# A change to a kernel

A Trainium2 kernel in raw Bass. Each change is traced through the code before it is run; then its result is given, and at the end why.

## The inputs

From the reference program:

~~~python
kernel_name = 'mk_gnn_preln_d4_gnn_r8_54a30b'
~~~

The reference program's inputs, by name, type and shape:

~~~text
x: float32 [6250, 128]
src: int32 [200000]
dst: int32 [200000]
edge_attr_32: float32 [200000, 32]
edge_attr_50: float32 [200000, 50]
edge_weight: float32 [200000]
node_vec1: float32 [6250, 1]
L0_gnn_W1: float32 [128, 128]
L0_gnn_W2: float32 [128, 128]
L0_gnn_w_ih: float32 [384, 256]
L0_gnn_w_hh: float32 [384, 128]
L0_gnn_b_ih: float32 [384]
L0_gnn_b_hh: float32 [384]
L1_gnn_W1: float32 [128, 128]
L1_gnn_b1: float32 [128]
L1_gnn_g1: float32 [128]
L1_gnn_bt1: float32 [128]
L1_gnn_W2: float32 [128, 128]
L1_gnn_b2: float32 [128]
L1_gnn_g2: float32 [128]
L1_gnn_bt2: float32 [128]
L2_gnn_We1: float32 [288, 256]
L2_gnn_be1: float32 [256]
L2_gnn_We2: float32 [256, 128]
L2_gnn_be2: float32 [128]
L2_gnn_g_msg: float32 [128]
L2_gnn_b_msg: float32 [128]
L2_gnn_Wn1: float32 [256, 256]
L2_gnn_bn1: float32 [256]
L2_gnn_Wn2: float32 [256, 128]
L2_gnn_bn2: float32 [128]
L2_gnn_g_node: float32 [128]
L2_gnn_b_node: float32 [128]
L3_gnn_mlp_w1: float32 [128, 50]
L3_gnn_mlp_b1: float32 [128]
L3_gnn_mlp_w2: float32 [128, 128]
L3_gnn_mlp_b2: float32 [128]
L3_gnn_lin1_w: float32 [128, 128]
L3_gnn_lin2_w: float32 [128, 128]
L3_gnn_lin2_b: float32 [128]
~~~

## The kernel

This version passes the check below. Parts that the changes do not touch are left out, as marked.

~~~python
from contextlib import ExitStack
import numpy as np
import concourse.bass as bass
from concourse import mybir
F32 = mybir.dt.float32
I32 = mybir.dt.int32
BF16 = mybir.dt.bfloat16
ALU = mybir.AluOpType
ACT = mybir.ActivationFunctionType
AX_X = mybir.AxisListType.X
P = 128
N = 6250
# ... lines 13 to 15 left out
BUCKETS = -(-N // P)
# ... lines 17 to 37 left out
GRP = 2
HALF = P // GRP
GROUPS = BUCKETS * P // GRP
KEYS = BUCKETS * GRP
NBATCH = -(-(ET + GROUPS - 1) // HALF)
CELLS = NBATCH * HALF
LG = CELLS // P
LP = 4
RING = 6
CP = 8
CB = HALF // CP
NOH = 4
NOH0 = 2
CQ = CP // 2
HALVES = HALF // CQ
TG = 3
# ... lines 54 to 64 left out
TGS = -(-BUCKETS // TG)
# ... lines 66 to 70 left out
def over_quads(eng, *steps):
    def turn(i, b):
        for step, lag in steps:
            at = i + (b - lag) // NB
            if not isinstance(at, int) or 0 <= at < NI:
# ... lines 76 to 85 left out
        self.sem, self.names = sem, names.split()
# ... lines 87 to 92 left out
def build(nc, a, out_x):
    es = ExitStack()
    def sb(name, shape, dt=F32, ctx=None):
        return (ctx or es).enter_context(nc.sbuf_tensor(name, shape, dt))
# ... lines 97 to 99 left out
    def sem(name):
        stage_sems.append(nc.alloc_semaphore(name))
        return stage_sems[-1]
# ... lines 103 to 121 left out
    adj_save = dram("adj_save", (NBATCH, P, HALF * KEYS), BF16)
    with es:
# ... lines 124 to 126 left out
        iota = numbers[:, 0:P]
# ... lines 128 to 153 left out
        def stage_lists(key_tab, lo_tab, w_tab, rel_tab, dst_tab, first_row):
            NL = 2 * TK + RK
            columns = (range(0, TK), range(TK, 2 * TK), range(2 * TK, NL))
            with ExitStack() as ctx:
# ... lines 158 to 185 left out
                slots = sb("l_slots", [LG, 2, GRP, HALF], F32, ctx)
                rels = sb("l_rels", [LG, 2, GRP, HALF], F32, ctx)
# ... lines 188 to 194 left out
                loaded, x_in, consts, vec = sem("l_loaded"), sem("l_x_in"), sem("l_consts"), sem("l_vec")
# ... lines 196 to 209 left out
                with nc.Block() as block:
# ... lines 211 to 240 left out
                    def _(g):
                        g.iota(numbers[:, :], [[1, GRP * P]], 0, 0, allow_small_or_imprecise_dtypes=True).then_inc(consts, 1)
                        for at in columns:
                            g.iota(tno[:, at.start:at.stop], [[P, len(at)]], 0, 1, allow_small_or_imprecise_dtypes=True).then_inc(consts, 1)
                        g.iota(number[:, :], [[1, P]], 0, P, allow_small_or_imprecise_dtypes=True).then_inc(consts, 1)
                        g.memset(ident[:, :], 0.0).then_inc(consts, 1)
                        g.memset(earlier[:, :], 1.0).then_inc(consts, 1)
                        g.wait_ge(consts, 7)
                        g.affine_select(out=ident[:, :], in_=ident[:, :], compare_op=ALU.not_equal, fill=1.0, base=0,
                                        pattern=[[-1, P]], channel_multiplier=1).then_inc(consts, 1)
                        g.affine_select(out=earlier[:, :], in_=earlier[:, :], compare_op=ALU.is_gt, fill=0.0, base=0,
                                        pattern=[[1, LG]], channel_multiplier=-1).then_inc(consts, 1)
                        g.memset(one[:, :], 1.0).then_inc(consts, 1)
                        g.wait_ge(tiles_known, 1)
                        for k, (which, g0, m) in enumerate(groups):
                            if k >= RING:
                                g.wait_ge(turned, before[k - RING + 1])
                            if which == 2:
                                at = 2 * LG + g0
                                g.indirect_dma_start(ends[:, k % RING, :, :, :].rearrange("p j k e -> p (j k e)"), None,
                                                     a["edge_ends"].rearrange("(r q) w -> r (q w)", q=RQ),
                                                     bass.IndirectOffsetOnAxis(ap=tix_i[:, at:at + 1], axis=0)).then_inc(ends_in[k % RING], 16)
                                continue
                            for j in range(m):
                                at = which * LG + g0 + j
                                g.indirect_dma_start(ends[:, k % RING, j, :, :].rearrange("p k e -> p (k e)"), None, a["edge_ends"],
                                                     bass.IndirectOffsetOnAxis(ap=tix_i[:, at:at + 1], axis=0)).then_inc(ends_in[k % RING], 16)
# ... lines 268 to 270 left out
                    def _(v):
# ... lines 272 to 284 left out
                        v.wait_ge(consts, 10)
# ... lines 286 to 293 left out
                        for k, (oh, w) in enumerate(((ohg, LG), (ohr, P))):
                            v.tensor_tensor(oh[:, :, :], part[:, k, :].unsqueeze(2).to_broadcast([P, NL, w]),
                                            numbers[:, 0:w].unsqueeze(1).to_broadcast([P, NL, w]), ALU.is_equal).then_inc(oh_made, 1)
# ... lines 297 to 345 left out
                        for k, (which, g0, m) in enumerate(groups):
# ... lines 347 to 368 left out
                            v.tensor_scalar(here[:, 0, 0:m, :], rel[:, 0:m, :], 0.0, None, ALU.is_equal)
                            then(v.tensor_scalar(here[:, 1, 0:m, :], rel[:, 0:m, :], 1.0, None, ALU.is_equal))
# ... lines 371 to 376 left out
                    def _(pe):
# ... lines 378 to 382 left out
                        pe.wait_ge(consts, 10)
# ... lines 384 to 405 left out
                    def _(s):
                        s.wait_ge(small_turned, 1)
                        s.copy(rel_tab[:, :, :].rearrange("p k g -> p (k g)"), ps_small[:, 0:2 * LG])
                        s.copy(dst_tab[:, :, :].rearrange("p k g -> p (k g)"), ps_small[:, 2 * LG:4 * LG])
# ... lines 410 to 414 left out
                        for k, (which, g0, m) in enumerate(groups):
                            for j in range(m):
# ... lines 417 to 419 left out
                                if which == 1:
                                    s.copy(edge_tab[:, :, cols], pt[at % 4][:, 0:3 * P].rearrange("p (k t) -> p k t", k=3)).then_inc(taken, 1)
                                    continue
                                if which == 2:
# ... lines 424 to 426 left out
                                    s.copy(run_tab[:, 0, here_n, j], pt[at % 4][:, 0:P])
                                    s.copy(run_tab[:, 1:3, here_n, j].bitcast(F32), pt[at % 4][:, P:3 * P].rearrange("p (k t) -> p k t", k=2)).then_inc(taken, 1)
                                    continue
                                s.copy(key_tab[:, cols], pt[at % 4][:, 0:P])
                                s.copy(lo_tab[:, cols], pt[at % 4][:, P:2 * P])
                                s.copy(w_tab[:, cols], pt[at % 4][:, 2 * P:3 * P]).then_inc(taken, 1)
        def buckets_of(eng, n):
            word = eng.value_load(bucket_row[0:1, bass.ds(n, 1)], min_val=0, max_val=(1 << 28) - 1)
# ... lines 435 to 469 left out
        def first_bucket(eng, row, n):
            return eng.value_load(row[0:1, bass.ds(n, 1)], min_val=0, max_val=NT - GRP)
        def place_hot(v, oh, rel_tab, g, k):
            return v.tensor_scalar(oh[:, k, :], numbers[:, :], rel_tab[:, k, bass.ds(g, 1)], None, ALU.is_equal)
        def rev_in_x():
            return x.rearrange("p t d -> p (t d)")[:, 0:(NT - 1) * (D + 1)].rearrange("p (t d) -> p t d", t=NT - 1)
        def run_bucket(eng, n, e):
            word = eng.value_load(run_row[0:1, bass.ds(RPB // 2 * n + e // 2, 1)], min_val=0, max_val=(1 << 14) - 1)
            return nc.s_assert_within(eng.snap((word >> (7 * (e % 2))) & 127), 0, BUCKETS - 1,
                                      skip_runtime_bounds_check_because="buckets are held to this range when the words are made")
        def stage_gru_sums(fwd, key_tab, lo_tab, w_tab, dst_tab):
            with ExitStack() as ctx:
                A = sb("g_A", [P, 2, KEYS, HALF], F32, ctx)
                AT = sb("g_AT", [P, 2, TG * P], F32, ctx)
                koh = sb("g_koh", [P, 2, 2, KEYS, CQ], BF16, ctx)
                kw = sb("g_kw", [P, NOH0, CP, KEYS], F32, ctx)
                loh = sb("g_loh", [P, NOH0, CP, P], F32, ctx)
                number = sb("g_number", [P, KEYS, CQ], BF16, ctx)
                hrow = sb("g_hrow", [P, 2, D + 1], F32, ctx)
                runs = sb("g_runs", [P, 2, 3, RD], I32, ctx)
                G = sb("g_G", [P, GR, RQ, D + 1], F32, ctx)
                Gw = sb("g_Gw", [P, 2, RQ, D + 2], F32, ctx)
                roh = sb("g_roh", [P, 2, RQ, P], F32, ctx)
                rev = rev_in_x()
                ps_cell = [ps(f"g_ps_cell{k}", ctx) for k in range(2)]
                ps_turn = [ps(f"g_ps_turn{k}", ctx) for k in range(2)]
                ps_rev = [ps(f"g_ps_rev{k}", ctx) for k in range(2)]
                ps_run = [ps(f"g_ps_run{k}", ctx) for k in range(2)]
# ... lines 498 to 503 stand in the diff
                def known(n):
                    return not isinstance(n, int) or 0 <= n < NBATCH
                def reversed_at(s):
                    return [(-2, TGS - 2), (-2, TGS - 1)] if s == 0 else [(-1, s - 1)]
                def tiles_of(k):
                    return range(TG * k, min(TG * (k + 1), BUCKETS))
                def over_bodies(eng, body):
                    over_batches(eng, body, peeled=2)
                    for bb in range(2):
                        body(NBATCH // 2, bb)
                with nc.Block() as block:
                    @block.sync
                    def _(sp):
                        def load(i, bb):
                            n = 2 * i + bb
                            if not (isinstance(n, int) and n < 2):
                                sp.wait_ge(weighted, RPB * (n - 1))
                            sp.dma_start(runs[:, bb, :, :], run_save[:, :, bass.ds(n * RD, RD)]).then_inc(runs_in[bb], 16)
                        over_batches(sp, load)
                    @block.gpsimd
# ... lines 524 to 529 stand in the diff
                            g.wait_ge(runs_in[n % 2], 16 * (n // 2 + 1))
                            for e in range(RPB):
                                m = RPB * n + e
                                if m >= GR:
                                    g.wait_ge(weighted, m - GR + 1)
                                for q in range(RQ):
                                    g.indirect_dma_start(G[:, e % GR, q, 0:D], None, table,
                                                         bass.IndirectOffsetOnAxis(ap=runs[:, n % 2, 0, RQ * e + q:RQ * e + q + 1], axis=0)
                                                         ).then_inc(rows_in[e % GR], 16)
                                if e == RPB - GR:
                                    if n >= 2:
                                        g.wait_ge(rev_made, TGS * (n - 1))
                                    g.indirect_dma_start(hrow[:, n % 2, 0:D], None, table,
                                                         bass.IndirectOffsetOnAxis(ap=dst_tab[:, n % 2, n // 2:n // 2 + 1], axis=0)
                                                         ).then_inc(gathered[n % 2], 16)
                        for b in range(2):
                            g.wait_ge(gathered[b], 16 * (NBATCH // 2))
                    @block.vector
                    def _(v):
                        v.memset(rev[:, :, :], 0.0).then_inc(rev_added, 2)
# ... lines 550 to 556 stand in the diff
                                if not known(m):
                                    continue
                                at = tiles_of(k)
                                v.wait_ge(rev_made, TGS * m + k + 1)
                                if not (isinstance(m, int) and m == 0):
                                    v.wait_ge(rev_added, TGS * (m - 1) + k + 3)
                                v.tensor_tensor(rev[:, at.start:at.stop, :], rev[:, at.start:at.stop, :],
                                                ps_rev[(back + n_parity[0] + k) % 2][:, 0:len(at) * (D + 1)].rearrange("p (t d) -> p t d", t=len(at)),
                                                ALU.add).then_inc(rev_added, 1)
                        n_parity = [0]
                        def add_run(n, s):
                            if s not in ADD_AT:
                                return
                            back, e = ADD_AT[s]
                            if not known(n + back):
                                return
                            m = RPB * (n + back) + e
                            at = bass.ds(run_bucket(v, n + back, e), 1)
                            v.wait_ge(run_made, m + 1)
# ... lines 576 to 593 stand in the diff
                            for cc in range(CB):
                                n_then, s = (n, 2 * cc - 4) if cc >= 2 else (n - 1, 2 * cc + HALVES - 4)
                                n_parity[0] = bb if cc >= 2 else 1 - bb
# ... lines 597 to 609 stand in the diff
                                s.wait_ge(runs_in[bb], 16 * (i + 1))
                            if not (isinstance(m, int) and m < 2):
                                s.wait_ge(run_made, m - 1)
                            for q in range(RQ):
                                last = s.activation(roh[:, e % 2, q, :], iota, ACT.Abs, bias=runs[:, bb, 1, RQ * e + q:RQ * e + q + 1].bitcast(F32), scale=-1.0)
                            last.then_inc(away, 1)
                            s.wait_ge(away, m + 1)
                            s.activation(roh[:, e % 2, :, :], roh[:, e % 2, :, :], ACT.Relu, bias=1.0, scale=-1.0)
                        def weigh_run(n, bb, e):
# ... lines 619 to 623 left out
                        def body(i, bb):
                            n = 2 * i + bb
                            for q in range(HALVES):
                                if known(n):
                                    s.wait_ge(built, HALVES * n + q + 1 + 2 * NOH0)
                                    if q == 0 and known(n - 2):
                                        s.wait_ge(applied, n - 1)
                                    s.copy(A[:, bb, :, q * CQ:(q + 1) * CQ], ps_cell[q % 2][:, 0:CQ * KEYS].rearrange("p (c k) -> p k c", k=KEYS)).then_inc(evacd, 1)
                                m = n - 1
                                if known(m):
                                    for k in (q,) if q < HALVES - 1 else (q, q + 1):
                                        g = TGS * m + k
                                        w = len(tiles_of(k)) * P
                                        b = (1 - bb + k) % 2
                                        s.wait_ge(turned, g + 1)
                                        if not (isinstance(g, int) and g < 2):
# ... lines 640 to 645 stand in the diff
                                        weigh_run(n, bb, SCALE_AT[q])
                        over_bodies(s, body)
                    @block.tensor
                    def _(pe):
                        pe.sem_inc(built, 2 * NOH0)
                        pe.sem_inc(evacd, 2)
                        pe.sem_inc(at_ready, 2)
                        def make_cells(n, q):
                            g = HALVES * n + q
                            if q % 2 == 0:
                                pe.wait_ge(oh_ready, CB * n + q // 2 + 1)
                            pe.wait_ge(evacd, g + 1)
                            for r in range(CQ):
                                b, cell = q // 2 % NOH0, q % 2 * CQ + r
                                last = pe.matmul(ps_cell[q % 2][:, r * KEYS:(r + 1) * KEYS], loh[:, b, cell, :], kw[:, b, cell, :], start=True, stop=True)
# ... lines 661 to 671 left out
                        def turn(m, b, k):
# ... lines 673 to 676 left out
                            for t, hi in enumerate(tiles_of(k)):
                                last = pe.transpose(ps_turn[(b + k) % 2][:, t * P:(t + 1) * P],
                                                    A[:, b, GRP * hi:GRP * (hi + 1), :].rearrange("p j c -> p (j c)"), ident[:, :])
                            last.then_inc(turned, 1)
                        def sum_run(n, e):
                            m = RPB * n + e
                            pe.wait_ge(weighted, m + 1)
                            if not (isinstance(m, int) and m < 2):
# ... lines 685 to 688 left out
                        def body(i, bb):
                            n = 2 * i + bb
                            for q in range(HALVES):
                                if known(n):
                                    make_cells(n, q)
                                for back, k in reversed_at(q):
                                    if known(n + back):
                                        backward(n + back, (bb + back) % 2, i - 1 if back == -2 or bb == 0 else i, k)
                                if known(n - 1):
# ... lines 698 to 701 left out
                                if known(n) and q in RUN_AT:
                                    sum_run(n, RUN_AT[q])
                        over_bodies(pe, body)
        def chunk(c):
            return bass.ds(c * CT, CT)
        def spread(ap):
            return ap.unsqueeze(2).to_broadcast([P, CT, D])
        def across(ap):
            return ap.unsqueeze(1).to_broadcast([P, CT, D])
# ... lines 711 to 715 left out
        def stage_gru_nodes(fwd):
            with ExitStack() as ctx:
# ... lines 718 to 733 left out
                ps_turn = [ps(f"u_ps_turn{k}", ctx) for k in range(3)]
# ... lines 735 to 750 left out
                with nc.Block() as block:
# ... lines 752 to 764 left out
                    def _(pe):
                        def turn(c):
# ... lines 767 to 770 left out
                            for k in range(3):
                                for t in range(count(c)):
                                    rows = nodes[:, c % 2, k, t, :] if k < 2 else hin[:, CT * c + t, :]
                                    last = pe.transpose(ps_turn[k][:, t * P:(t + 1) * P], rows, ident[:, :])
# ... lines 775 to 813 left out
                    def _(v):
                        def means(c):
                            if c >= 2:
                                v.wait_ge(turned, c - 1)
                            for k, rows in enumerate((fwd, rev)):
                                v.tensor_tensor(nodes[:, c % 2, k, 0:count(c), :], rows[:, tiles_in(c), 0:D],
                                                inv[:, k, tiles_in(c)].unsqueeze(2).to_broadcast([P, count(c), D]), ALU.mult).then_inc(means_ready, 1)
# ... lines 821 to 889 left out
                    def _(s):
                        def take(c):
# ... lines 892 to 895 left out
                            for k in range(3):
                                last = s.copy(fm[:, c % 2, k, 0:cols(c)], ps_turn[k][:, 0:cols(c)])
# ... lines 898 to 915 left out
        def stage_cf_table(h):
            with ExitStack() as ctx:
# ... lines 918 to 920 left out
                ps_turn = [ps(f"t3_ps_turn{k}", ctx) for k in range(2)]
# ... lines 922 to 928 left out
                with nc.Block() as block:
# ... lines 930 to 938 left out
                    def _(pe):
                        def turn(c):
                            if c >= 2:
                                pe.wait_ge(fm_ready, c - 1)
                            for t in range(count(c)):
                                last = pe.transpose(ps_turn[c % 2][:, t * P:(t + 1) * P], h[:, QT * c + t, 0:D], ident[:, :])
# ... lines 945 to 957 left out
                    def _(s):
                        for c in range(NQ):
# ... lines 960 to 962 left out
                            s.copy(fm[:, c % 2, 0:cols(c)], ps_turn[c % 2][:, 0:cols(c)]).then_inc(fm_ready, 1)
# ... lines 964 to 970 left out
        def stage_gcn_rows(name, acc, parts, w_name, dis, h=None, y=None, bn=None):
            with ExitStack() as ctx:
# ... lines 973 to 976 left out
                ps_turn = [ps(f"{name}_ps_turn{k}", ctx) for k in range(2)]
# ... lines 978 to 985 left out
                with nc.Block() as block:
# ... lines 987 to 991 left out
                    def _(pe):
                        pe.wait_ge(loaded, 16)
                        def turn(c):
                            if c >= 2:
                                pe.wait_ge(fm_ready, c - 1)
                            for t in range(CT):
                                last = pe.transpose(ps_turn[c % 2][:, t * P:(t + 1) * P], h[:, c * CT + t, 0:D], ident[:, :])
# ... lines 999 to 1030 left out
                    def _(s):
                        for n in range(NCH + 3):
                            if n < NCH:
                                if n >= 2:
                                    s.wait_ge(product, n - 1)
                                if h is not None:
                                    s.wait_ge(turned, n + 1)
                                    s.copy(fm[:, n % 2, :], ps_turn[n % 2][:, :]).then_inc(fm_ready, 1)
# ... lines 1039 to 1041 left out
                            if 0 <= c < NCH:
                                s.wait_ge(scaled, c + 1)
                                s.copy(parts[:, at(c), 0, :], acc[:, at(c), :]).then_inc(part1, 1)
                            c = n - 2
                            if 0 <= c < NCH:
                                s.wait_ge(rest1, c + 1)
                                s.copy(parts[:, at(c), 1, :], rest[:, c % 2, 0:many(c), :]).then_inc(part2, 1)
                            c = n - 3
                            if c >= 0:
                                s.wait_ge(rest2, c + 1)
                                s.copy(parts[:, at(c), 2, :], last_rest[:, c % 2, 0:many(c), :])
        def stage_adj_sums(name, acc, parts, rel_tab, first_row, key_tab, lo_tab):
            with ExitStack() as ctx:
                A = sb(f"{name}_A", [P, 2, KEYS, HALF], BF16, ctx)
                koh = sb(f"{name}_koh", [P, NOH, 2, KEYS, CP // 2], BF16, ctx)
                loh = sb(f"{name}_loh", [P, NOH, 2, P, CP // 2], BF16, ctx)
                number = sb(f"{name}_number", [P, P, CP // 2], BF16, ctx)
# ... lines 1059 to 1063 left out
                numbered, oh_ready, built = sem(f"{name}_numbered"), sem(f"{name}_oh_ready"), sem(f"{name}_built")
# ... lines 1065 to 1067 left out
                with nc.Block() as block:
                    @block.gpsimd
                    def _(g):
                        g.iota(number[:, :, :], [[1, P], [0, CP // 2]], 0, 0, allow_small_or_imprecise_dtypes=True).then_inc(numbered, 1)
                    @block.sync
                    def _(sp):
                        def store(i, bb):
                            sp.wait_ge(evacd, CB * (2 * i + bb + 1) + 2)
                            sp.dma_start(adj_save[bass.ds(2 * i + bb, 1)].rearrange("o p k -> p (o k)"),
# ... lines 1077 to 1081 left out
                    def _(v):
# ... lines 1083 to 1088 left out
                        def add_up(i, bb):
                            n = 2 * i + bb
                            at = bass.ds(first_bucket(v, first_row, n), GRP)
# ... lines 1092 to 1095 left out
                        def one_hots(i, bb):
                            n = 2 * i + bb
                            for cc in range(CB):
                                c = CB * n + cc
                                b = cc % NOH
                                v.wait_ge(built, c + 1)
                                for tab, oh, k0, many in ((lo_tab, loh, 0, P), (key_tab, koh, 1, KEYS)):
                                    last = v.tensor_tensor(
                                        oh[:, b, :, :, :],
                                        tab[:, bass.ds(c * CP, CP)].rearrange("p (u r) -> p u r", u=2).unsqueeze(2).to_broadcast([P, 2, many, CP // 2]),
                                        number[:, k0:k0 + many, :].unsqueeze(1).to_broadcast([P, 2, many, CP // 2]), ALU.is_equal)
                                last.then_inc(oh_ready, 1)
                                if cc == 2 and not (isinstance(n, int) and n < 3):
                                    add_up(i - 1 - (1 - bb), 1 - bb)
                                if cc == 3 and not (isinstance(n, int) and n < 2):
                                    reduce(i - 1, bb)
                        v.sem_inc(added, 1)
                        over_batches(v, one_hots, peeled=2)
# ... lines 1114 to 1118 left out
                    def _(s):
                        def take_cells(i, bb):
                            n = 2 * i + bb
                            for cc in range(CB):
                                c = CB * n + cc
                                s.wait_ge(built, c + 1 + NOH)
                                if cc == 0 and not (isinstance(n, int) and n < 2):
                                    s.wait_ge(applied, n - 1)
                                    s.wait_ge(stored[bb], 16 * i)
                                for u in range(2):
                                    c0 = cc * CP + u * (CP // 2)
                                    last = s.copy(A[:, bb, :, c0:c0 + CP // 2],
                                                  ps_cell[cc % 2][u][:, 0:CP // 2 * KEYS].rearrange("p (c k) -> p k c", k=KEYS))
# ... lines 1132 to 1134 left out
                    def _(pe):
# ... lines 1136 to 1150 left out
                        def cells(i, bb):
                            n = 2 * i + bb
                            for cc in range(CB):
                                c = CB * n + cc
                                pe.wait_ge(oh_ready, c + 1)
                                pe.wait_ge(evacd, c + 1)
                                for u in range(2):
                                    for r in range(CP // 2):
                                        last = pe.matmul(ps_cell[cc % 2][u][:, r * KEYS:(r + 1) * KEYS], loh[:, cc % NOH, u, :, r],
                                                         koh[:, cc % NOH, u, :, r], start=True, stop=True)
                                last.then_inc(built, 1)
                                if cc and not (isinstance(n, int) and n == 0):
                                    if cc == 1:
                                        pe.wait_ge(evacd, CB * n + 2)
                                        pe.wait_ge(reduced, n)
                                    apply(1 - bb, range(7 * (cc - 1), 7 * cc))
                                if cc == 5 and not (isinstance(n, int) and n < 2):
                                    place(n - 2, bb)
                        def last_one():
                            pe.wait_ge(evacd, CB * NBATCH + 2)
# ... lines 1171 to 1174 left out
                        over_batches(pe, cells, last_one)
        def stage_adj_again(name, acc, parts, rel_tab, first_row):
            AB = 4
            with ExitStack() as ctx:
                A = sb(f"{name}_A", [P, AB, KEYS, HALF], BF16, ctx)
# ... lines 1180 to 1186 left out
                with nc.Block() as block:
# ... lines 1188 to 1194 left out
                    def _(v):
                        def add_up(n):
                            at = bass.ds(first_bucket(v, first_row, n), GRP)
# ... lines 1198 to 1232 left out
        def stage_gcn_norm(name, acc, dis, y, bn, par_name):
            with ExitStack() as ctx:
# ... lines 1235 to 1239 left out
                ps_turn = ps(f"{name}_ps_turn", ctx)
# ... lines 1241 to 1244 left out
                with nc.Block() as block:
# ... lines 1246 to 1249 left out
                    def _(pe):
                        T.start(pe)
                        with pe.Fori(0, NCH) as c:
                            pe.wait_ge(*V.now("cur", c))
                            pe.wait_ge(*S.before("y", c))
                            for t in range(CT):
                                last = pe.transpose(ps_turn[:, t * P:(t + 1) * P], cur[:, t, :], ident[:, :])
# ... lines 1257 to 1277 left out
                    def _(s):
                        S.start(s)
                        s.wait_ge(loaded, 16)
                        with s.Fori(0, NCH) as c:
                            s.wait_ge(*T.now("turned", c))
                            s.activation(y[:, bass.ds(c * CH, CH)], ps_turn[:, :], ACT.Identity, bias=par[:, 0:1]).then_inc(S.sem, 1)
# ... lines 1284 to 1321 left out
        def stage_dis(dis):
            root, known = sem("root"), sem("known")
            with nc.Block() as block:
                @block.scalar
                def _(s):
                    s.wait_ge(known, 1)
                    s.activation(dis[:, :], dis[:, :], ACT.Sqrt).then_inc(root, 1)
                @block.vector
                def _(v):
                    v.tensor_scalar(dis[:, :], deg[:, :, 1], 1.0, None, ALU.add).then_inc(known, 1)
                    v.wait_ge(root, 1)
                    v.reciprocal(dis[:, :], dis[:, :])
        def stage_mp_tables(h, own):
            with ExitStack() as ctx:
# ... lines 1336 to 1339 left out
                ps_turn = [ps(f"m_ps_turn{k}", ctx) for k in range(2)]
# ... lines 1341 to 1348 left out
                with nc.Block() as block:
                    @block.sync
                    def _(sp):
                        loader(sp, loaded, [(w[:, :, :], a["l2_we1n"]), (be1[:, :], a["l2_be1"].to_broadcast([P, 2 * D]))])
                        sp.dma_start(own[BN:P, :, :], a["l2_we1e"].unsqueeze(1).to_broadcast([DE2, NBK, 2 * D])).then_inc(saved, 16)
# ... lines 1354 to 1364 left out
                    def _(pe):
                        def turn(c):
                            if c >= 2:
                                pe.wait_ge(fm_ready, c - 1)
                            for t in range(QT):
                                last = pe.transpose(ps_turn[c % 2][:, t * P:(t + 1) * P], h[:, QT * c + t, :], ident[:, :])
# ... lines 1371 to 1390 left out
                    def _(v):
                        v.wait_ge(loaded, 32)
                        for c in range(NQ):
                            v.wait_ge(dst_made, c + 1)
                            for k in range(len(buckets_in(c)) // 2):
                                last = v.tensor_tensor(own[0:BN, QB * c + 2 * k:QB * c + 2 * k + 2, :],
                                                       ps_dst[c % 2 * 2 + k][0:BN, :].rearrange("p (t d) -> p t d", t=2),
                                                       be1[0:BN, :].unsqueeze(1).to_broadcast([BN, 2, 2 * D]), ALU.add)
                            last.then_inc(own_ready, 1)
                    @block.scalar
                    def _(s):
                        def take_turned(c):
# ... lines 1403 to 1406 left out
                            s.copy(fm[:, c % 2, :], ps_turn[c % 2][:, 0:QN]).then_inc(fm_ready, 1)
                        take_turned(0)
                        for c in range(NQ):
# ... lines 1410 to 1414 left out
                            s.copy(rows[:, c % 2, 0:2, :].rearrange("p t d -> p (t d)"), ps_src[0][:, :])
                            s.copy(rows[:, c % 2, 2, :], ps_src[1][:, 0:2 * D]).then_inc(rows_ready, 1)
        def stage_mp_edges(edge_tab, own, hid):
            with ExitStack() as ctx:
# ... lines 1419 to 1424 left out
                ps_turn = [ps(f"p_ps_turn{k}", ctx) for k in range(2)]
                ps_pre = [ps(f"p_ps_pre{k}", ctx) for k in range(4)]
                ps_sum = [ps(f"p_ps_sum{k}", ctx) for k in range(2)]
                rel_ready, gidx_ready, away, oh_ready = (sem(f"p_{k}") for k in ("rel_ready", "gidx_ready", "away", "oh_ready"))
# ... lines 1429 to 1433 left out
                with nc.Block() as block:
                    @block.sync
                    def _(sp):
                        def load(i, b):
                            n = NB * i + b
                            at = [sp.value_load(tile_row[0:1, bass.ds(i * U + H * b + q, 1)], min_val=0, max_val=(ET - 1) * P) for q in range(H)]
                            sp.wait_ge(product, n + 1)
                            sp.nop(nofuse=True)
                            for q in range(H):
                                sp.dma_start(lhs[BN:P, b, q, :], a["edge32"][:, bass.ds(at[q], P)]).then_inc(edges_in[b], 16)
                        over_quads(sp, (load, 0))
                    @block.gpsimd
                    def _(g):
                        def gather(i, b):
                            g.wait_ge(gidx_ready, NB * i + b + 1)
                            g.nop(nofuse=True)
                            for q in range(H):
                                g.indirect_dma_start(G[:, H * b + q, :], None, table2,
                                                     bass.IndirectOffsetOnAxis(ap=gidx[:, b, q:q + 1], axis=0)).then_inc(gathered[b], 16)
                        over_quads(g, (gather, 0))
                    @block.vector
                    def _(v):
# ... lines 1456 to 1464 left out
                        def add_up(i, b):
                            n = NB * i + b
                            bucket = buckets_of(v, n)
                            for q in range(H):
                                at = bass.ds(bucket[q], 1)
# ... lines 1470 to 1476 left out
                    def _(s):
                        def one_hot(i, b):
                            n = NB * i + b
                            s.wait_ge(summed, 2 * n + 2)
                            s.copy(gidx[:, b, :], edge_tab[:, 0, bass.ds(i * U + H * b, H)]).then_inc(gidx_ready, 1)
                            s.copy(rel[:, b, :], edge_tab[:, 1, bass.ds(i * U + H * b, H)]).then_inc(rel_ready, 1)
                            s.wait_ge(rel_ready, n + 1)
                            for q in range(H):
                                last = s.activation(oh[:, b, q, :], iota[:, 0:BN], ACT.Abs, bias=rel[:, b, q:q + 1], scale=-1.0)
                            last.then_inc(away, 1)
                            s.wait_ge(away, n + 1)
                            s.activation(oh[:, b, :, :], oh[:, b, :, :], ACT.Relu, bias=1.0, scale=-1.0).then_inc(oh_ready, 1)
                        def take_ohT(i, b):
# ... lines 1490 to 1492 left out
                            s.copy(lhs[0:BN, b, :, :].rearrange("p q e -> p (q e)"), ps_turn[b % 2][0:BN, :]).then_inc(ohT_ready, 1)
# ... lines 1494 to 1501 left out
                    def _(pe):
                        pe.sem_inc(summed, 2 * NB)
                        pe.sem_inc(product, NB)
                        def turn_oh(i, b):
                            n = NB * i + b
                            pe.wait_ge(oh_ready, n + 1)
                            pe.wait_ge(ohT_ready, n + 1)
                            for q in range(H):
                                last = pe.transpose(ps_turn[b % 2][0:BN, q * P:(q + 1) * P], oh[:, b, q, :], ident[:, :])
                            last.then_inc(turned, 1)
                        def products(i, b):
# ... lines 1513 to 1517 left out
                            for q in range(H):
                                last = pe.matmul(ps_pre[b % 2 * 2 + q // 2][:, q % 2 * 2 * D:(q % 2 + 1) * 2 * D], lhs[:, b, q, :],
                                                 own[:, bass.ds(bucket[q], 1), :].rearrange("p o d -> p (o d)"), start=True, stop=True)
# ... lines 1521 to 1531 left out
        def stage_mp_nodes(hid):
            with ExitStack() as ctx:
# ... lines 1534 to 1573 left out
                def rows_of(c, ap):
                    return ap.unsqueeze(1).to_broadcast([P, count(c), D])
                def per_node(c, ap):
                    return ap[:, tiles_in(c)].unsqueeze(2).to_broadcast([P, count(c), D])
                def flat(c, ap):
                    return ap[:, tiles_in(c), :].rearrange("p t d -> p (t d)")
                with nc.Block() as block:
                    @block.sync
                    def _(sp):
                        loader(sp, loaded, [
                            (we2[:, :, :], a["l2_we2"]), (be2[:, :], a["l2_be2"].to_broadcast([P, D])), (wn1[:, :, :], a["l2_wn1"]),
                            (bn1[:, :], a["l2_bn1"]), (wn2[:, :, :], a["l2_wn2"]),
                            (rowp[:, :, :], a["l2_rows"].unsqueeze(0).to_broadcast([P, 5, D])), (mask[:, :], a["mask"])])
# ... lines 1587 to 1752 left out
                    def _(s):
                        def take_hidT(c):
# ... lines 1755 to 1757 left out
                            for k in range(2):
                                last = s.copy(hidT[:, c % 2, k, 0:cols(c)], ps_a[c % 2][k][:, 0:cols(c)])
# ... lines 1760 to 1768 left out
                        def take_aggT(c):
# ... lines 1770 to 1772 left out
                            s.copy(aggT[:, c % 2, 0:cols(c)], ps_t[c % 2][:, 0:cols(c)]).then_inc(aggT_ready, 1)
# ... lines 1774 to 1826 left out
        def stage_cf_edges(edge_tab, acc, fac):
            with ExitStack() as ctx:
# ... lines 1829 to 1846 left out
                cur_ready, gidx_ready, oh_ready = sem("c_cur_ready"), sem("c_gidx_ready"), sem("c_oh_ready")
# ... lines 1848 to 1853 left out
                with nc.Block() as block:
                    @block.sync
                    def _(sp):
# ... lines 1857 to 1859 left out
                        def load(i, b):
                            n = NB * i + b
                            at = [sp.value_load(tile_row[0:1, bass.ds(i * U + H * b + q, 1)], min_val=0, max_val=(ET - 1) * P) for q in range(H)]
                            sp.wait_ge(linear, n + 1)
                            sp.nop(nofuse=True)
                            for q in range(H):
                                sp.dma_start(ed[0:DE3, b, q * P:(q + 1) * P], a["edge50"][:, bass.ds(at[q], P)]).then_inc(edges_in[b], 16)
                        over_quads(sp, (load, 0))
                    @block.gpsimd
                    def _(g):
# ... lines 1870 to 1874 left out
                        def gather(i, b):
                            g.wait_ge(gidx_ready, NB * i + b + 1)
                            g.nop(nofuse=True)
                            for q in range(H):
                                g.indirect_dma_start(G[:, H * b + q, :], None, table,
                                                     bass.IndirectOffsetOnAxis(ap=gidx[:, b, q:q + 1], axis=0)).then_inc(gathered[b], 16)
                        over_quads(g, (gather, 0))
                    @block.vector
                    def _(v):
# ... lines 1884 to 1894 left out
                        def one_hot(i, b):
                            n = NB * i + b
                            v.wait_ge(cur_ready, n + 1)
                            for q in range(H):
                                last = v.tensor_scalar(oh[:, b, q, :], iota[:, 0:BN], cur[:, b, q, 0:1], cur[:, b, q, 1:2], ALU.is_equal, ALU.mult)
                            last.then_inc(oh_ready, 1)
# ... lines 1901 to 1905 left out
                        def add_up(i, b):
# ... lines 1907 to 1909 left out
                            for q in range(H):
                                at = bass.ds(bucket[q], 1)
# ... lines 1912 to 1917 left out
                    def _(s):
                        s.wait_ge(loaded, 64)
                        s.preload_act_table_set("natural_log_exp_and_others")
                        def fetch(i, b):
                            n = NB * i + b
                            s.wait_ge(summed, n + 1)
                            s.copy(gidx[:, b, :], edge_tab[:, 0, bass.ds(i * U + H * b, H)]).then_inc(gidx_ready, 1)
                            s.copy(cur[:, b, :, 1], fac[:, bass.ds(i * U + H * b, H)])
                            s.copy(cur[:, b, :, 0], edge_tab[:, 1, bass.ds(i * U + H * b, H)]).then_inc(cur_ready, 1)
                        def softplus(i, b):
# ... lines 1928 to 1930 left out
                            if not (isinstance(n, int) and n < 2):
# ... lines 1932 to 1940 left out
                    def _(pe):
# ... lines 1942 to 1947 left out
                        def line(i, b):
                            n = NB * i + b
                            pe.wait_ge(edges_in[b], 16 * H * (i + 1))
                            if not (isinstance(n, int) and n < 2):
# ... lines 1952 to 1971 left out
        def stage_cf_nodes(acc):
            with ExitStack() as ctx:
# ... lines 1974 to 1979 left out
                ps_turn = [ps(f"f_ps_turn{k}", ctx) for k in range(2)]
# ... lines 1981 to 1990 left out
                with nc.Block() as block:
# ... lines 1992 to 2009 left out
                    def _(pe):
                        def turn(c):
                            if c >= 2:
                                pe.wait_ge(fm_ready, c - 1)
                            for j, bucket in enumerate(range(QB * c, min(QB * (c + 1), NBK))):
                                last = pe.transpose(ps_turn[c % 2][:, j * BN:(j + 1) * BN], acc[0:BN, bucket, :], ident[0:BN, 0:BN])
# ... lines 2016 to 2045 left out
                    def _(s):
                        def take_turned(c):
# ... lines 2048 to 2050 left out
                            s.copy(fm[:, c % 2, 0:cols(c)], ps_turn[c % 2][:, 0:cols(c)]).then_inc(fm_ready, 1)
# ... lines 2052 to 2060 left out
                            s.activation(p, u, ACT.Relu).then_inc(act_step, 1)
                            s.activation(m, u, ACT.Abs).then_inc(act_step, 1)
                            s.wait_ge(act_step, 4 * c + 2)
                            s.activation(m, m, ACT.Exp, scale=-1.0).then_inc(act_step, 1)
                            s.wait_ge(act_step, 4 * c + 3)
                            s.activation(m, m, ACT.Ln, bias=1.0).then_inc(act_step, 1)
        graph = es.enter_context(ExitStack())
        key_tab = sb("key_tab", [P, CELLS], BF16, graph)
        lo_tab = sb("lo_tab", [P, CELLS], BF16, graph)
        rel_tab = sb("rel_tab", [P, 2, LG], F32, graph)
# ... lines 2071 to 2077 stand in the diff
            stage_gru_sums(fwd, key_tab, lo_tab, w_tab, dst_tab)
            stage_done()
            stage_gru_nodes(fwd)
            stage_done()
        with ExitStack() as l1:
            dis = sb("dis", [P, NT], F32, l1)
            bn = sb("bn", [P, 2], F32, l1)
            stage_dis(dis)
            stage_done()
            acc = sb("acc", [P, NT, D], F32, l1)
            with ExitStack() as first:
# ... lines 2089 to 2095 left out
                stage_adj_sums("a1", acc, parts, rel_tab, first_row, key_tab, lo_tab)
# ... lines 2097 to 2142 left out
def laid_out(inputs):
# ... lines 2144 to 2148 left out
    r = {"x": nm(f["x"]), "mask": nm(f["node_vec1"])[:, :, 0].copy()}
# ... lines 2150 to 2200 left out
~~~

## The check

Each version is built for the chip and then run in the instruction-level simulator with its race detector on. The run must end, and the outputs must be finite and agree with the reference within bounds. A version can fail by a data race, a semaphore race, a deadlock, NaN or inf, wrong values, a read of memory that it has not written, or a refusal by the build. The simulator fills memory that was never written with NaN and refuses most reads of bytes that still belong to an earlier tile. The race detector takes semaphore waits and drains, with what follows from them, as order. Queue order serves between TensorE's matmuls and transposes, except in the row-tile case below; on another engine it does not order a compute instruction's write after an earlier compute instruction's read, whatever the distance. It also counts as data races, when nothing orders them, two engines on one PSUM bank and 32-partition quadrant, reads included; two matmuls from different row tiles of one tiling mode into one bank and quadrant; and two Pool instructions in which different Q7 cores both read or both write the same 16 partitions, the cores being counted from each operand's start partition. A wait on an engine's compute instruction covers its earlier compute instructions. Most reads of SBUF or PSUM bytes last written under another tensor's name are refused, padding included.

## Change 1, to the kernel above

~~~diff
--- before.py
+++ after.py
@@ -498,6 +498,9 @@
                 consts, koh_made, oh_ready, built, evacd = (sem(f"g_{k}") for k in ("consts", "koh_made", "oh_ready", "built", "evacd"))
                 turned, at_ready, rev_made, rev_added, applied = (sem(f"g_{k}") for k in ("turned", "at_ready", "rev_made", "rev_added", "applied"))
                 away, weighted, run_made, added = (sem(f"g_{k}") for k in ("away", "weighted", "run_made", "added"))
+                numbers_made, w_made = sem("g_numbers_made"), sem("g_w_made")
+                lows = ps_turn[0][:, TG * P:(TG + 1) * P]
+                weights = [ps_turn[1][:, TG * P + b * HALF:TG * P + (b + 1) * HALF] for b in range(2)]
                 gathered = [sem(f"g_gathered{b}") for b in range(2)]
                 runs_in = [sem(f"g_runs_in{b}") for b in range(2)]
                 rows_in = [sem(f"g_rows_in{b}") for b in range(GR)]
@@ -524,6 +527,7 @@
                     def _(g):
                         g.iota(number[:, :, :], [[1, KEYS], [0, CQ]], 1, 0, allow_small_or_imprecise_dtypes=True).then_inc(consts, 1)
                         g.memset(hrow[:, :, D:D + 1], 1.0).then_inc(consts, 1)
+                        g.memset(w_tab[:, CELLS:CELLS + HALF], 0.0).then_inc(consts, 1)
                         g.memset(G[:, :, :, D:D + 1], 1.0).then_inc(consts, 1)
                         g.memset(Gw[:, :, :, D + 1:D + 2], 1.0).then_inc(consts, 1)
                         for n in range(NBATCH):
@@ -550,7 +554,8 @@
                         v.memset(fwd[:, :, :], 0.0).then_inc(added, 1)
                         v.wait_ge(rev_added, 2)
                         v.wait_ge(added, 1)
-                        v.wait_ge(consts, 4)
+                        v.wait_ge(consts, 5)
+                        v.wait_ge(numbers_made, 1)
                         def add_rev(n, s):
                             for back, k in reversed_at(s):
                                 m = n + back
@@ -576,18 +581,18 @@
                             v.wait_ge(added, m + 1)
                             v.tensor_tensor(fwd[:, at, :], fwd[:, at, :], ps_run[e % 2][:, 0:D + 2].rearrange("p (o d) -> p o d", o=1),
                                             ALU.add).then_inc(added, 1)
-                        def one_hots(c, b):
+                        def one_hots(c, b, parity):
                             v.wait_ge(built, 2 * c + 2)
                             cells = bass.ds(c * CP, CP)
                             v.tensor_tensor(koh[:, b % 2, :, :, :],
                                             key_tab[:, cells].rearrange("p (u r) -> p u r", u=2).unsqueeze(2).to_broadcast([P, 2, KEYS, CQ]),
                                             number[:, :, :].unsqueeze(1).to_broadcast([P, 2, KEYS, CQ]), ALU.is_equal).then_inc(koh_made, 1)
                             v.tensor_tensor(loh[:, b % NOH0, :, :], lo_tab[:, cells].unsqueeze(2).to_broadcast([P, CP, P]),
-                                            iota.unsqueeze(1).to_broadcast([P, CP, P]), ALU.is_equal)
+                                            lows.unsqueeze(1).to_broadcast([P, CP, P]), ALU.is_equal)
                             v.wait_ge(koh_made, c + 1)
                             v.tensor_tensor(kw[:, b % NOH0, :, :].rearrange("p (u r) k -> p u r k", u=2),
                                             koh[:, b % 2, :, :, :].rearrange("p u k r -> p u r k"),
-                                            w_tab[:, cells].rearrange("p (u r) -> p u r", u=2).unsqueeze(3).to_broadcast([P, 2, CQ, KEYS]),
+                                            weights[parity][:, b * CP:(b + 1) * CP].rearrange("p (u r) -> p u r", u=2).unsqueeze(3).to_broadcast([P, 2, CQ, KEYS]),
                                             ALU.mult).then_inc(oh_ready, 1)
                         def body(i, bb):
                             n = 2 * i + bb
@@ -597,13 +602,21 @@
                                 add_rev(n_then, s)
                                 add_run(n_then, s)
                                 if known(n):
-                                    one_hots(CB * n + cc, cc)
+                                    if cc == 0:
+                                        v.wait_ge(w_made, n + 1)
+                                    one_hots(CB * n + cc, cc, bb)
                                 add_rev(n_then, s + 1)
                                 add_run(n_then, s + 1)
                         over_bodies(v, body)
                     @block.scalar
                     def _(s):
-                        s.wait_ge(consts, 4)
+                        s.wait_ge(consts, 5)
+                        s.copy(lows, iota).then_inc(numbers_made, 1)
+                        s.copy(weights[0], w_tab[:, 0:HALF]).then_inc(w_made, 1)
+                        def next_weights(n, bb):
+                            if not (isinstance(n, int) and n == 0):
+                                s.wait_ge(oh_ready, CB * n)
+                            s.copy(weights[1 - bb], w_tab[:, bass.ds((n + 1) * HALF, HALF)]).then_inc(w_made, 1)
                         def make_run_oh(i, n, bb, e):
                             m = RPB * n + e
                             if e == 0:
@@ -640,6 +653,8 @@
                                             s.wait_ge(rev_made, g - 1)
                                         s.copy(AT[:, b, 0:w], ps_turn[b][:, 0:w]).then_inc(at_ready, 1)
                                 if known(n):
+                                    if q == 7 and known(n + 1):
+                                        next_weights(n, bb)
                                     if q in OH_AT:
                                         make_run_oh(i, n, bb, OH_AT[q])
                                     if q in SCALE_AT:
@@ -2071,7 +2086,7 @@
         first_row = sb("first_row", [1, NBATCH], I32, graph)
         with ExitStack() as l0:
             dst_tab = sb("dst_tab", [P, 2, LG], I32, l0)
-            w_tab = sb("w_tab", [P, CELLS], F32, l0)
+            w_tab = sb("w_tab", [P, CELLS + HALF], F32, l0)
             stage_lists(key_tab, lo_tab, w_tab, rel_tab, dst_tab, first_row)
             stage_done()
             fwd = sb("fwd", [P, NT, D + 2], F32, l0)
~~~

### Trace

1. Hunks, in the diff's order.
 - Hunk 1 adds semaphores `g_numbers_made` and `g_w_made`. It adds `lows`, columns 384:512 of `ps_turn[0]`, and `weights[0]`, `weights[1]`, columns 384:448 and 448:512 of `ps_turn[1]`.
 - Hunk 2 adds a Pool memset of `w_tab[:, CELLS:CELLS+HALF]`, with `consts` +1.
 - Hunk 3 makes Vector wait for `consts` 5 and `numbers_made` 1.
 - Hunk 4: `one_hots` reads `lows` instead of `iota`, and `weights[parity]` instead of `w_tab`.
 - Hunk 5: Vector waits for `w_made` n+1 at `cc == 0`. ScalarE gains two starting copies and `next_weights`.
 - Hunk 6 calls `next_weights` at `q == 7`.
 - Hunk 7 widens `w_tab` by HALF fp32, 256 bytes per partition.

2. Constants: GRP = 2, HALF = 64, BUCKETS = 49, KEYS = 98, CP = 8, CB = 8, CQ = 4, HALVES = 16, TG = 3, TGS = 17. A PSUM bank has 512 fp32 columns. The turns use `ps_turn[b][:, 0:w]` with w at most 384, so columns 384:512 are byte-disjoint from them. The definition of `ps` is left out. `make_cells` fills 4*98 = 392 columns of a sibling tensor and other stages fill up to 4*128 = 512, so a full bank each is consistent.

3. Are the new operands legal? `loh` takes `lo_tab` (SBUF) and `lows` (PSUM). `kw` takes `koh` (SBUF) and `weights` (PSUM). Each instruction has one PSUM tensor input, within the Trainium skill's PSUM page limit of one for VectorE. ScalarE writes `lows` and `weights` into PSUM, in fp32 if `ps` gives F32. The Pool memset goes to SBUF. Legality closes here.

4. Do the counts of `consts` agree? Pool increments it for `number`, `hrow`, `w_tab`, `G` and `Gw`: 5. Both waiters now ask for 5, so it closes.

5. Who writes the new bytes before their first read? `lows` is copied once, and Vector waits `numbers_made` 1. `weights[0]` is copied with `w_made` 1, and Vector at n = 0 waits for 1. At n = 0, q = 7, ScalarE copies columns 64:128 of `w_tab` into `weights[1]`, bringing `w_made` to 2; n = 1 waits for 2. In general `next_weights(n)` brings it to n+2, as body n+1 needs. For n = NBATCH-1 in symbolic form the read is CELLS:CELLS+64, which is inside the widened tensor and covered by the memset through `consts` 5. Initialisation closes.

6. Can the refill overwrite weights still in use? `next_weights(n)` overwrites `weights[1-bb]`, which served batch n-1, after waiting `oh_ready` 8n. That is every `one_hots` of batches 0 to n-1. At n = 1 it waits for 8, which is all of batch 0. No overwrite. For n = 0 the other slot has no earlier reader.

7. Can the new waits form a cycle? At batch n, q = 7, ScalarE has waited for `built` 16n+8+4, which needs PE halves up to q = 7 and Vector chunks 8n to 8n+3. None of these needs `w_made` n+2. The wait for `oh_ready` 8n is long met. Vector asks for n+2 only at batch n+1. No cycle on the printed lines.

8. Do transposes damage the stored values? They write columns 0:384 only. A start flag would clear bits and not data, and `lows` and `weights` are never accumulated onto. Values survive.

9. Is bank sharing ordered? The PSUM page of the Trainium skill says two engines on one bank and quadrant collide even at disjoint columns, reads against reads included, and the stated check counts this. So each Vector read of `lows` must be ordered against every PE write and ScalarE read of `ps_turn[0]`, and each read of `weights` against those of `ps_turn[1]`.

10. Take batch n = 1, bb = 1, q = 0. `built` starts at 2*NOH0 = 4 and gains 1 per half, so after the 16 halves of batch 0 it is 20. PE runs `make_cells(1, 0)`, waiting `oh_ready` 9 (chunks 0 to 8), and brings `built` to 21. ScalarE waits `built` 16+0+1+4 = 21, evacuates, then for m = 0, k = 0 has b = (1-1+0)%2 = 0, waits `turned` 1 and runs
 `s.copy(AT[:, b, 0:w], ps_turn[b][:, 0:w])`
 which reads bank `ps_turn[0]`. The transposes counted by `turned` 1 wrote that same bank: `ps_turn[(b + k) % 2]` with b = 0, k = 0.

11. Vector meanwhile does `one_hots(9, 1, 1)`. Its wait is `v.wait_ge(built, 2 * c + 2)` = 20, met at the end of batch 0. It then reads `lows`, in bank `ps_turn[0]`, across all 128 partitions for 8*128 elements each.

12. Does another wait put this Vector read after ScalarE's copy? `w_made` 2 comes from ScalarE at batch 0, q = 7, which is earlier. Before `one_hots` at cc = 1, n_then = 0 and s = 14. `reversed_at(14)` gives m = -1, which `known` rejects, so there is no `rev_made` wait. `add_run(0, 14)` can wait only for a run of batch 0 or earlier; the contents of `ADD_AT` are left out, but `sum_run` for batch 0 is issued in PE body 0, ahead of this turn. `koh_made` 10 is Vector's own. Nothing orders Vector after the copy.

13. Does a wait put ScalarE's copy after this Vector read? The copy needs `built` 21, built from chunk 8, and `turned` 1. The `rev_made` wait is skipped for g = 0. `oh_ready` 10 is first asked for by PE at q = 2, in `make_cells(1, 2)`. The backward matmuls and `at_ready` come after the copy. The turn's own waits (lines 673 to 676) are left out. The diff changes nothing in that engine, and the formerly private bank gave the turn no cause to wait for one-hots of chunk 9. If the turn for k = 0 is issued at q = 0 or 1, it too is unordered against the read.

14. Could an unseen turn wait save one pair only? Steady state repeats the pattern. PE turns one group per half, alternating banks, while Vector prepares one chunk ahead and its `loh` operation reads `ps_turn[0]` every chunk. The `add_rev` waits trail by four halves, so they cover only old turns. The `kw` operation reads `ps_turn[1]` in the same way against odd-parity turns and copies. The initial guard `numbers_made` orders only the fill.

15. Is the ScalarE refill a further case? `next_weights` writes `ps_turn[1]` while Vector reads the other half of that bank for chunks of batch n. At n = 0, q = 7 there is no `oh_ready` wait; `built` 12 covers chunks up to 3. Vector's chunk 4 waits for `built` 10 and reads `weights[0]`. ScalarE's write to `weights[1]` in the same bank and quadrants is unordered with it. This pair comes in batch 0, earlier than step 10. Chunk 5, which needs `built` 12, is no better ordered.

16. Weighing: counts, values, legality and progress all hold on the printed lines. The fault is bank sharing without ordering. The first clear pair is the refill against Vector's `kw` reads in batch 0, then the turn traffic against `lows` and `weights` from batch 1. The forecast is a data race through PSUM bank conflict.

Verdict before the run: it fails with a data race (chance of passing: 3 in 100).

### Result

The version failed with a data race.

~~~text
PsumBankConflict: PSUM bank conflict (core 0): Activation WRITE(g_ps_turn1) and the earlier DVE READ(g_ps_turn1) both use PSUM bank 3, partitions 0-31, and nothing orders them: the earlier instruction is DVE instruction #283 and engine Activation is only synchronized with DVE instructions through #279.
Prior Instruction I-7530 : DVE TensorTensor wait:S[g_koh_made]>=5 out=[dt.float32@g_kw_set:[[1568, 128], [1, 784]]] in=[dt.bfloat16@g_koh_set:[[1568, 128], [392, 2], [1, 4], [4, 98]], dt.float32@g_ps_turn1_set+416:[[512, 128], [1, 8], [0, 98]]] op=AluOpType.mult  update:S[g_oh_ready]++1
Current Instruction I-9257 : ACT TensorCopy out=[dt.float32@g_ps_turn1_set+448:[[512, 128], [1, 64]]] in=[dt.float32@w_tab_set+64:[[4800, 128], [1, 64]]]  update:S[g_w_made]++1
~~~

## Trying a fix

Step 15 found this pair: I-9257 refills g_ps_turn1+448, and I-7530, Vector's kw multiply of chunk 4 (koh_made 5), reads +416; both use bank 3. Steps 10 to 14 name its siblings. Held tables need a bank used only by Vector after the fill.

~~~diff
--- before.py
+++ after.py
@@ -493,5 +493,6 @@
                 rev = rev_in_x()
                 ps_cell = [ps(f"g_ps_cell{k}", ctx) for k in range(2)]
-                ps_turn = [ps(f"g_ps_turn{k}", ctx) for k in range(2)]
+                ps_turn = 2 * [ps("g_ps_turn", ctx)]
+                held = ps("g_ps_held", ctx)
                 ps_rev = [ps(f"g_ps_rev{k}", ctx) for k in range(2)]
                 ps_run = [ps(f"g_ps_run{k}", ctx) for k in range(2)]
@@ -500,6 +501,6 @@
                 away, weighted, run_made, added = (sem(f"g_{k}") for k in ("away", "weighted", "run_made", "added"))
                 numbers_made, w_made = sem("g_numbers_made"), sem("g_w_made")
-                lows = ps_turn[0][:, TG * P:(TG + 1) * P]
-                weights = [ps_turn[1][:, TG * P + b * HALF:TG * P + (b + 1) * HALF] for b in range(2)]
+                lows = held[:, 0:P]
+                weights = [held[:, P + b * HALF:P + (b + 1) * HALF] for b in range(2)]
                 gathered = [sem(f"g_gathered{b}") for b in range(2)]
                 runs_in = [sem(f"g_runs_in{b}") for b in range(2)]
@@ -605,4 +606,8 @@
                                     if cc == 0:
                                         v.wait_ge(w_made, n + 1)
+                                        if known(n + 1):
+                                            if not (isinstance(n, int) and n == 0):
+                                                v.wait_ge(oh_ready, CB * n)
+                                            v.tensor_copy(weights[1 - bb], w_tab[:, bass.ds((n + 1) * HALF, HALF)]).then_inc(w_made, 1)
                                     one_hots(CB * n + cc, cc, bb)
                                 add_rev(n_then, s + 1)
@@ -614,8 +619,4 @@
                         s.copy(lows, iota).then_inc(numbers_made, 1)
                         s.copy(weights[0], w_tab[:, 0:HALF]).then_inc(w_made, 1)
-                        def next_weights(n, bb):
-                            if not (isinstance(n, int) and n == 0):
-                                s.wait_ge(oh_ready, CB * n)
-                            s.copy(weights[1 - bb], w_tab[:, bass.ds((n + 1) * HALF, HALF)]).then_inc(w_made, 1)
                         def make_run_oh(i, n, bb, e):
                             m = RPB * n + e
@@ -654,6 +655,4 @@
                                         s.copy(AT[:, b, 0:w], ps_turn[b][:, 0:w]).then_inc(at_ready, 1)
                                 if known(n):
-                                    if q == 7 and known(n + 1):
-                                        next_weights(n, bb)
                                     if q in OH_AT:
                                         make_run_oh(i, n, bb, OH_AT[q])
@@ -690,4 +689,5 @@
                                 pe.wait_ge(evacd, HALVES * (m + 1) + 2)
                             pe.wait_ge(at_ready, g + 1)
+                            pe.wait_ge(at_ready, TGS * m + k + 2)
                             for t, hi in enumerate(tiles_of(k)):
                                 last = pe.transpose(ps_turn[(b + k) % 2][:, t * P:(t + 1) * P],
~~~

After ScalarE's fills, only Vector touches the held bank; its refill waits for oh_ready 8n, and the next batch waits for w_made n+2. Eight PSUM tensors remain. One turn bank requires copy g-1 before turn g: at_ready starts at 2, so the count is g+2. The new stall is likely only turn 16 after turn 15; a cycle through the unseen run schedule is the main risk, judged small. Chance of passing: 86 in 100.

The patched version passed the check.

The run confirms that the patched version passes in the simulator; it was not run on a chip. The patch cures the fault: after the fills `held` belongs to Vector alone. A bank of Vector's own is one way and not a need: the rule asks only that the accesses of different engines be ordered. It gives up the second turn bank, so a turn can no longer overlap the previous turn's copy, and moves the refill from ScalarE to Vector. No run tested the `at_ready` wait alone, and its freedom from a cycle was judged partly on left-out lines.

## Why change 1 failed

The rule comes from the stated check and from the Trainium skill's PSUM page: two engines on one bank and 32-partition quadrant need an order, even at disjoint columns. Before the change Vector took `iota` and `w_tab` from SBUF and did not touch the turn banks.

A chip would be harmed if the two accesses overlap: the page measures `PSUM_COLLISION` for VectorE against ScalarE, with colliding readers mostly getting wrong data.

The trace in hindsight. Step 15 decided it and holds.

Step 14's "PE turns one group per half" is false: there are 17 groups for 16 halves, and ScalarE takes two at the last, `else (q, q + 1)`.

Steps 10 to 14 describe a second fault, turn traffic against `lows` and `weights`. The failing run stopped before it, so no run showed it. Step 13 partly rests on left-out lines of `turn` and guesses that the turn had no cause to wait. The patched version has neither pair, since the tables have left the turn bank and Vector makes the refills. Step 2's doubt about a full bank is settled by the 512-element row in the message.

To carry over. When constants or double buffers move into spare columns of a PSUM bank already in use, order every pair of engines on that bank and quadrant, including a refill of one half against reads of the other. Semaphores that only protect the bytes are not enough.
